# A change to a kernel

A Trainium2 kernel in Tile for eight cores. Each change is traced through the code before it is run; then its result is given, and at the end why.

## The inputs

From the reference program:

~~~python
kernel_name = 'mk_seq_postln_d2_jaxref_r8_0e98e3'
~~~

The reference program's inputs, by name, type and shape, before any split over the cores:

~~~text
L0_attn_x: bfloat16 [8, 256, 256]
L0_attn_w_qkv: bfloat16 [256, 768]
L0_attn_w_out: bfloat16 [256, 256]
L0_attn_ln_scale: bfloat16 [16]
L0_attn_ln_bias: bfloat16 [16]
L0_ffn_w_gate: bfloat16 [1024, 256]
L0_ffn_w_up: bfloat16 [1024, 256]
L0_ffn_w_down: bfloat16 [256, 1024]
L1_attn_wq: bfloat16 [256, 256]
L1_attn_wk: bfloat16 [256, 256]
L1_attn_wv: bfloat16 [256, 256]
L1_attn_wo: bfloat16 [256, 256]
L1_attn_rel_pos: bfloat16 [127, 8]
L1_ffn_router_w: bfloat16 [8, 256]
L1_ffn_w_gate: bfloat16 [8, 256, 176]
L1_ffn_w_up: bfloat16 [8, 256, 176]
L1_ffn_w_down: bfloat16 [8, 176, 256]
L1_ffn_sw_gate: bfloat16 [256, 704]
L1_ffn_sw_up: bfloat16 [256, 704]
L1_ffn_sw_down: bfloat16 [704, 256]
L1_ffn_shared_gate_w: bfloat16 [256]
~~~

## The kernel

This version passes the check below.

~~~python
from contextlib import ExitStack
import ml_dtypes
import numpy as np
import concourse.bass as bass
from concourse import mybir
from concourse.kernels.custom_comms.mesh import tile_mesh_allgather_device
_CORES = ("core_a", "core_b", "hbm")
BF = mybir.dt.bfloat16
F32 = mybir.dt.float32
ACT = mybir.ActivationFunctionType
ALU = mybir.AluOpType
AX = mybir.AxisListType
EPS = 1e-5
LIFT = 70.0
FLOOR = 1e-26
PHASE1 = """
p P 6 p P p 2 p P 1 P 6 p P T a p P a A A 3 a A a A a A a a a 6 A A 6 f D A A f A A A f T T f f f F F F q q 4 F F F q R 8 Q 3 Q 3 Q
"""
PHASE2 = """
a a a a a a a a A a A a A a A a A a A m A n A m A A n m n A A A n m n M m N n M m N N n M N n n
"""
PHASE3 = """
M N M N M N N N
"""
def input_shard_spec():
    return {"L0_attn_x": (_CORES, None, None)}
class _Table:
    def __init__(self):
        self.parts, self.off, self.pos = [], {}, 0
    def add(self, name, arr):
        arr = np.asarray(arr, np.float32)
        full = np.zeros((128, arr.shape[1]), np.float32)
        full[: arr.shape[0]] = arr
        self.parts.append(full)
        self.off[name] = (self.pos, arr.shape[0], arr.shape[1])
        self.pos += arr.shape[1]
    def data(self):
        return np.concatenate(self.parts, 1).astype(ml_dtypes.bfloat16)
def _tables():
    p = np.arange(128)
    d = p % 16
    early, late = _Table(), _Table()
    inv = 1.0 / 10000.0 ** (np.arange(0, 16, 2, dtype=np.float32) / 16)
    ang = np.arange(256, dtype=np.float32)[None, :] * inv[d % 8][:, None]
    early.add("cos", np.cos(ang))
    early.add("sin", np.where(d < 8, 1.0, -1.0)[:, None] * np.sin(ang))
    blk = (p[:, None] // 16 == p[None, :] // 16) / 16.0
    cen = np.eye(128) - blk
    early.add("center", cen)
    early.add("centerp", cen[np.where(d < 8, p + 8, p - 8)])
    early.add("mean", blk)
    early.add("ident", np.eye(128))
    early.add("ident2", 2 * np.eye(128))
    early.add("rep16", np.arange(16)[:, None] == d[None, :])
    early.add("mask2", np.stack([(p % 32) // 16 == v for v in range(2)], 1))
    early.add("mask4", np.stack([(p % 64) // 8 == v for v in range(4)], 1))
    early.add("sign", np.where(p % 64 < 32, 1.0, -1.0)[:, None])
    bound = np.stack([(p % 64 >= 32) & ((p % 32) // 8 == v) for v in range(4)], 1)
    early.add("bound", bound * -1.0 / np.sqrt(8.0) * (1 + 2.0**-7))
    sel = np.zeros((9, 256))
    sel[:8, :128] = np.arange(8)[:, None] == p[None, :] // 16
    sel[8, 128:] = 1
    late.add("sel", 0.5 * sel)
    src = np.clip(318 - np.arange(512), 0, 126)
    late.add("toep", np.arange(127)[:, None] == src[None, :])
    return early, late
def kernel(tc, ins, outs):
    nc = tc.nc
    pe, act, dve, pool = nc.tensor, nc.scalar, nc.vector, nc.gpsimd
    early, late = _tables()
    etab = nc.inline_tensor(early.data(), name="etab")
    ltab = nc.inline_tensor(late.data(), name="ltab")
    with ExitStack() as es:
        W = es.enter_context(tc.tile_pool(name="w", bufs=1))
        S = es.enter_context(tc.tile_pool(name="s", bufs=2))
        R2 = es.enter_context(tc.tile_pool(name="r2", bufs=3))
        R4 = es.enter_context(tc.tile_pool(name="r4", bufs=8))
        PC = es.enter_context(tc.tile_pool(name="pc", bufs=2, space=bass.MemoryType.PSUM))
        phase = es.enter_context(ExitStack())
        pools = {}
        def open_pools(**bufs):
            phase.close()
            for tag, n in bufs.items():
                pools[tag] = phase.enter_context(tc.tile_pool(name="p" + tag, bufs=n, space=bass.MemoryType.PSUM))
        def pa(name, dt=F32, n=1024):
            return pools["a"].tile([128, n], dt, name=name, tag="a")
        def pb(name, dt=F32, n=512):
            return pools["b"].tile([128, n], dt, name=name, tag="b")
        def pc_(name, dt=F32, n=512):
            return PC.tile([128, n], dt, name=name, tag="c")
        open_pools(z=1, b=5)
        pwz = pools["z"].tile([128, 512], F32, name="pwz")
        wz = W.tile([128, 512], BF, name="wz")
        wz1 = W.tile([128, 1], BF, name="wz1")
        dve.memset(wz1[:], 1.0)
        dve.memset(wz[:], 0.0)
        for i in range(8):
            pe.matmul(pwz[:], lhsT=wz[:, 0:128], rhs=wz[:], start=True, stop=True)
        wqkv = W.tile([128, 2, 768], BF, name="wqkv")
        wqs = ins["L0_attn_w_qkv"].rearrange("(k p) e -> p k e", p=128)
        act.dma_start(out=wqkv[:, :, 0:512], in_=wqs[:, :, 0:512])
        xT = W.tile([128, 2, 256], BF, name="xT")
        nc.sync.dma_start_transpose(out=xT[:], in_=ins["L0_attn_x"][0, :, :])
        ct = W.tile([128, early.pos], BF, name="ct")
        nc.sync.dma_start(out=ct[:], in_=etab[:, :])
        act.dma_start(out=wqkv[:, :, 512:768], in_=wqs[:, :, 512:768])
        lnv = W.tile([16, 2], BF, name="lnv")
        act.dma_start(out=lnv[:, 0:1], in_=ins["L0_attn_ln_scale"].rearrange("(p o) -> p o", o=1))
        act.dma_start(out=lnv[:, 1:2], in_=ins["L0_attn_ln_bias"].rearrange("(p o) -> p o", o=1))
        relp = W.tile([127, 8], BF, name="relp")
        act.dma_start(out=relp[:], in_=ins["L1_attn_rel_pos"][:, :])
        lt = W.tile([128, late.pos], BF, name="lt")
        act.dma_start(out=lt[:], in_=ltab[:, :])
        act.preload_act_table_set("natural_log_exp_and_others")
        x = W.tile([128, 2, 256], BF, name="x")
        nc.sync.dma_start(out=x[:], in_=ins["L0_attn_x"].rearrange("o (t p) e -> p (o t) e", p=128))
        wout = W.tile([128, 2, 256], BF, name="wout")
        nc.sync.dma_start(out=wout[:], in_=ins["L0_attn_w_out"].rearrange("(k p) e -> p k e", p=128))
        wgT = W.tile([128, 2, 1024], BF, name="wgT")
        wuT = W.tile([128, 2, 1024], BF, name="wuT")
        wdT = W.tile([128, 8, 256], BF, name="wdT")
        waT = W.tile([128, 4, 2, 256], BF, name="waT")
        for sn, dst in (("L0_ffn_w_gate", wgT), ("L0_ffn_w_up", wuT), ("L0_ffn_w_down", wdT)):
            nc.sync.dma_start_transpose(out=dst[:], in_=ins[sn][:, :])
        for i, n in enumerate(("wq", "wk", "wv", "wo")):
            nc.sync.dma_start_transpose(out=waT[:, i, :, :], in_=ins["L1_attn_" + n][:, :])
        rsg = W.tile([9, 256], BF, name="rsg")
        nc.sync.dma_start(out=rsg[0:8, :], in_=ins["L1_ffn_router_w"][:, :])
        nc.sync.dma_start(out=rsg[8:9, :], in_=ins["L1_ffn_shared_gate_w"].rearrange("(o d) -> o d", o=1))
        wg1 = W.tile([128, 2, 2112], BF, name="wg1")
        wu1 = W.tile([128, 2, 2112], BF, name="wu1")
        for t, en, sn in ((wg1, "L1_ffn_w_gate", "L1_ffn_sw_gate"), (wu1, "L1_ffn_w_up", "L1_ffn_sw_up")):
            for k in range(2):
                nc.sync.dma_start(
                    out=t[:, k, 0:1408].rearrange("p (e i) -> p e i", e=8),
                    in_=ins[en][:, k * 128 : (k + 1) * 128, :].rearrange("e p i -> p e i"),
                )
            nc.sync.dma_start(out=t[:, :, 1408:2112], in_=ins[sn].rearrange("(k p) i -> p k i", p=128))
        wd1 = W.tile([128, 17, 256], BF, name="wd1")
        nc.sync.dma_start(
            out=wd1[:, 0:11, :],
            in_=ins["L1_ffn_w_down"].rearrange("e i h -> (e i) h").rearrange("(p c) h -> p c h", p=128),
        )
        nc.sync.dma_start(out=wd1[:, 11:16, :], in_=ins["L1_ffn_sw_down"][0:640, :].rearrange("(c p) h -> p c h", p=128))
        nc.sync.dma_start(out=wd1[0:64, 16, :], in_=ins["L1_ffn_sw_down"][640:704, :])
        def cst(name, a=0, b=None):
            tab, til = (early, ct) if name in early.off else (late, lt)
            o, rows, cols = tab.off[name]
            return til[0:rows, o + a : o + (cols if b is None else b)]
        ident = cst("ident")
        epsb = W.tile([128, 1], F32, name="epsb")
        dve.memset(epsb[:], EPS)
        lift = W.tile([128, 1], F32, name="lift")
        dve.memset(lift[:], LIFT)
        mhalf = W.tile([128, 1], F32, name="mhalf")
        dve.memset(mhalf[:], -0.5)
        va0 = W.tile([128, 2, 16, 17], BF, name="va0")
        pool.memset(va0[:], 1.0)
        va1 = W.tile([128, 2, 32, 9], BF, name="va1")
        pool.memset(va1[:], 1.0)
        one = W.tile([128, 128], F32, name="one")
        pool.memset(one[:], 1.0)
        msk = W.tile([128, 11], F32, name="msk")
        dve.tensor_copy(msk[:, 0:2], cst("mask2"))
        dve.tensor_scalar(msk[:, 2:6], cst("mask4"), float(1.0 / np.sqrt(8.0)), None, ALU.mult)
        dve.tensor_copy(msk[:, 6:10], cst("bound"))
        dve.tensor_copy(msk[:, 10:11], cst("sign"))
        def feat(src, dst, eng):
            ps = pb("ft", BF, 1024)
            for k in range(2):
                pe.transpose(ps[:, k * 128 : (k + 1) * 128], src[:, k * 128 : (k + 1) * 128], ident)
            v = ps[:, 0:256].rearrange("p (k t) -> p k t", k=2)
            if eng is act:
                act.copy(dst, v)
            else:
                eng.tensor_copy(dst, v)
        def ln_stats(src, eps=EPS):
            st = R2.tile([128, 6], F32, name="st")
            mv = R2.tile([128, 2], F32, name="mv")
            dve.bn_stats(st[:], src)
            dve.bn_aggr(mv[:], st[:])
            ve = R2.tile([128, 1], F32, name="ve")
            dve.tensor_scalar(ve[:], mv[:, 1:2], eps, None, ALU.add)
            rs = R2.tile([128, 1], F32, name="rs")
            pool.tensor_tensor(rs[:], ve[:], mhalf[:], ALU.pow)
            return mv, rs
        def ln_apply(src, stats, name):
            mv, rs = stats
            hi = S.tile([128, 256], BF, name=name)
            dve.tensor_scalar(hi[:], src, mv[:, 0:1], rs[:], ALU.subtract, ALU.mult)
            return hi
        def ln_rest(src, stats, hi, name):
            low = S.tile([128, 256], BF, name=name)
            dve.scalar_tensor_tensor(low[:], src, stats[1][:], hi[:], ALU.mult, ALU.subtract)
            return low
        def spin(n):
            for _ in range(n):
                pe.matmul(pwz[:, 0:256], lhsT=wz[:, 0:128], rhs=wz[:, 0:256], start=True, stop=True)
        def residual(ps, parts, lhs=None):
            for i, r in enumerate(parts):
                pe.matmul(ps, lhsT=ident if lhs is None else lhs, rhs=r, start=i == 0, stop=False, skip_group_check=True)
        x1s, x2s, x3s = {}, {}, {}
        lnc = W.tile([128, 2], F32, name="lnc")
        qn = W.tile([128, 2, 256], BF, name="qn")
        km = W.tile([128, 2, 2, 256], BF, name="km")
        ropes = []
        def l0_project(t):
            tq = slice(t * 128, (t + 1) * 128)
            pp = pb("pp")
            for g in range(4):
                for k in range(2):
                    pe.matmul(pp[:, g * 128 : (g + 1) * 128], lhsT=wqkv[:, k, g * 128 : (g + 1) * 128], rhs=xT[:, k, tq], start=k == 0, stop=k == 1)
            ppv = pp[:].rearrange("p (g t) -> p g t", g=4)
            yield
            if t == 1:
                pln = pb("pln")
                pe.matmul(pln[:, 0:2], lhsT=cst("rep16"), rhs=lnv[:, :], start=True, stop=True)
                dve.tensor_copy(lnc[:], pln[:, 0:2])
            ra = R2.tile([128, 4, 128], BF, name="ra")
            rb = R2.tile([128, 4, 128], BF, name="rb")
            dve.tensor_tensor(ra[:], ppv, cst("cos")[:, tq].unsqueeze(1).broadcast_to([128, 4, 128]), ALU.mult)
            ropes.append(dve.tensor_tensor(rb[:], ppv, cst("sin")[:, tq].unsqueeze(1).broadcast_to([128, 4, 128]), ALU.mult))
            yield
            pc = pc_("pc")
            pe.matmul(pc[:], lhsT=cst("center"), rhs=ra[:].rearrange("p a b -> p (a b)"), start=True, stop=False)
            pe.matmul(pc[:], lhsT=cst("centerp"), rhs=rb[:].rearrange("p a b -> p (a b)"), start=False, stop=True)
            sq = R2.tile([128, 512], BF, name="sq")
            act.square(sq[:], pc[:])
            yield
            pvv = pb("pvv")
            pe.matmul(pvv[:], lhsT=cst("mean"), rhs=sq[:], start=True, stop=True)
            rstd = R2.tile([128, 512], F32, name="rstd")
            act.activation(rstd[:], pvv[:], ACT.Ln, bias=epsb[:])
            act.activation(rstd[:], rstd[:], ACT.Exp, scale=-0.5)
            yield
            tn = R2.tile([128, 512], F32, name="tn")
            dve.scalar_tensor_tensor(tn[:], pc[:], lnc[:, 0:1], rstd[:], ALU.mult, ALU.mult)
            act.activation(qn[:, :, tq], tn[:, 0:256].rearrange("p (a b) -> p a b", a=2), ACT.Identity, bias=lnc[:, 1:2])
            for v in range(2):
                dve.tensor_scalar(km[:, :, v, tq], tn[:, 256:512].rearrange("p (a b) -> p a b", a=2), lnc[:, 1:2], msk[:, v : v + 1], ALU.add, ALU.mult)
            yield
            pv = pb("pv")
            for k in range(2):
                pe.matmul(pv[:, 0:256], lhsT=xT[:, k, tq], rhs=wqkv[:, k, 512:768], start=k == 0, stop=k == 1)
            act.copy(va0[:, t, :, 0:16], pv[:, 0:256].rearrange("p (h d) -> p h d", d=16))
            yield
        masks = [None]
        def l0_attention(t):
            av = pc_("av")
            nk = t + 1
            hp = 4 // nk
            todo = []
            def scores(g0, X):
                tiles = [pb("sc0_%d" % i) for i in range(2)]
                heads = [[], []]
                for hh in range(hp):
                    g, v = (hh // 2, hh % 2) if t == 0 else (g0, hh)
                    for kc in range(nk):
                        for i in range(2):
                            r = 2 * X + i
                            rows = slice(32 * r, 32 * r + 32)
                            o = (hh * nk + kc) * 128
                            pe.matmul(
                                tiles[i][:, o : o + 128], lhsT=km[rows, g, v, kc * 128 : (kc + 1) * 128],
                                rhs=qn[rows, g, t * 128 : (t + 1) * 128], start=True, stop=True,
                            )
                            heads[i].append((g * 8 + 2 * r + v, kc, o))
                for i in range(2):
                    s2 = R4.tile([128, 512], F32, name="s2")
                    act.square(s2[:], tiles[i][:])
                    s4 = R4.tile([128, 512], BF, name="s4")
                    if t == 1 and i == 1 and X == 1:
                        act.square(s4[:], s2[:])
                    else:
                        dve.tensor_tensor(s4[:], s2[:], s2[:], ALU.mult)
                    s4v = s4[:].rearrange("p (n k c) -> p n k c", k=nk, c=128)[:, :, nk - 1, :]
                    masks[0] = pool.affine_select(s4v, s4v, [[0, 4 // nk], [1, 128]], ALU.is_ge, 0.0, base=0, channel_multiplier=-1)
                    todo.append((s4, heads[i]))
            def sums():
                for _ in range(2):
                    s4, heads = todo.pop(0)
                    for h, kc, o in sorted(heads):
                        pe.matmul(av[:, h * 17 : (h + 1) * 17], lhsT=s4[:, o : o + 128], rhs=va0[:, kc, h, :], start=kc == 0, stop=kc == nk - 1)
            pairs = [(g0, X) for g0 in range(nk) for X in range(2)]
            for i, p in enumerate(pairs):
                scores(*p)
                yield
            while todo:
                sums()
                yield
            avv = av[:, 0:272].rearrange("p (h d) -> p h d", d=17)
            rec = R2.tile([128, 16], F32, name="rec")
            dve.reciprocal(rec[:], avv[:, :, 16])
            at = R2.tile([128, 256], BF, name="at")
            dve.tensor_tensor(
                at[:].rearrange("p (h d) -> p h d", d=16), avv[:, :, 0:16], rec[:].unsqueeze(2).broadcast_to([128, 16, 16]), ALU.mult
            )
            yield
            atT = S.tile([128, 2, 128], BF, name="atT")
            feat(at, atT[:], act)
            po = pb("po")
            residual(po[:, 0:256], [x[:, t, :]])
            for k in range(2):
                pe.matmul(po[:, 0:256], lhsT=atT[:, k, :], rhs=wout[:, k, :], start=False, stop=k == 1, skip_group_check=True)
            yield
            st = ln_stats(po[:, 0:256])
            yield
            hi = ln_apply(po[:, 0:256], st, "x1")
            x1s[t] = hi, ln_rest(po[:, 0:256], st, hi, "x1l")
            yield
        rT = W.tile([128, 2, 9], BF, name="rT")
        def router_weights():
            prt = pb("prt", BF, 1024)
            for k in range(2):
                pe.transpose(prt[:, k * 16 : k * 16 + 9], rsg[:, k * 128 : (k + 1) * 128], ident[0:9, 0:9])
            dve.tensor_copy(rT[:], prt[:, 0:32].rearrange("p (k n) -> p k n", k=2)[:, :, 0:9])
            yield
        ebias = W.tile([128, 2, 256], BF, name="ebias")
        fhl = W.tile([127, 2, 128], BF, name="fhl")
        inrange = W.tile([128, 1], F32, name="inrange")
        def bias_table():
            fcol = W.tile([127, 1], F32, name="fcol")
            with tc.issue_after(ropes[1].ins):
                dve.reduce_sum(fcol[:], relp[:], axis=AX.X)
            ff = W.tile([127, 128], F32, name="ff")
            dve.tensor_scalar(ff[:], one[0:127, :], fcol[:], 0.125, ALU.mult, ALU.mult)
            dve.tensor_copy(fhl[:, 0, :], ff[:])
            dve.tensor_tensor(fhl[:, 1, :], ff[:], fhl[:, 0, :], ALU.subtract)
            yield
            pt = pb("pt")
            for i in range(2):
                pe.matmul(pt[:], lhsT=fhl[:, i, :], rhs=cst("toep"), start=i == 0, stop=i == 1)
            yield
            nfmax = W.tile([128, 1], F32, name="nfmax")
            dve.tensor_reduce(nfmax[:], pt[:, 191:320], AX.X, ALU.max, negate=True)
            low = W.tile([128, 1], F32, name="low")
            dve.tensor_reduce(low[:], pt[:, 191:320], AX.X, ALU.min)
            pool.tensor_tensor(low[:], low[:], nfmax[:], ALU.add)
            pool.tensor_scalar(inrange[:], low[:], -80.0, None, ALU.is_ge)
            skew = W.tile([128, 512], BF, name="skew")
            act.activation(skew[:], pt[:], ACT.Exp, bias=nfmax[:])
            skd = nc.dram_tensor("skew_dram", [129 * 512], BF, kind="Internal")
            nc.sync.dma_start(out=skd[0 : 128 * 512].rearrange("(p c) -> p c", c=512), in_=skew[:])
            for kc in range(2):
                st = 255 - kc * 128
                nc.sync.dma_start(
                    out=ebias[:, kc, :], in_=skd[st : st + 511 * 128].rearrange("(p c) -> p c", c=511)[:, 0:256]
                )
            yield
        def gated(weights, xt, chunks, P, out, pg, pu):
            for ps, w in ((pg, weights[0]), (pu, weights[1])):
                for i, c in enumerate(chunks):
                    for k in range(2):
                        pe.matmul(ps[0:P, i * 128 : (i + 1) * 128], lhsT=w[:, k, c], rhs=xt[:, k, :], start=k == 0, stop=k == 1)
            m = len(chunks) * 128
            th = R2.tile([128, 512], BF, name="th")
            act.activation(th[0:P, 0:m], pg[0:P, 0:m], ACT.Tanh, scale=0.5)
            w = R2.tile([128, 512], BF, name="gw")
            dve.scalar_tensor_tensor(w[0:P, 0:m], th[0:P, 0:m], 1.0, pg[0:P, 0:m], ALU.add, ALU.mult)
            dve.tensor_tensor(out, w[0:P, 0:m], pu[0:P, 0:m], ALU.mult)
        def l0_ffn(t):
            x1, x1l = x1s[t]
            x1T = S.tile([128, 2, 128], BF, name="x1T")
            feat(x1, x1T[:], act)
            py = pc_("py")
            residual(py[:, 0:256], [x1[:], x1l[:]], cst("ident2"))
            h0 = S.tile([128, 8, 128], BF, name="h0")
            yield
            for c in range(0, 8, 4):
                pg, pu = pb("pg"), pb("pu")
                gated((wgT, wuT), x1T, [slice(i * 128, (i + 1) * 128) for i in range(c, c + 4)], 128, h0[:, c : c + 4, :].rearrange("p a b -> p (a b)"), pg, pu)
                yield
            for c in range(8):
                pe.matmul(py[:, 0:256], lhsT=h0[:, c, :], rhs=wdT[:, c, :], start=False, stop=c == 7, skip_group_check=True)
            yield
            st = ln_stats(py[:, 0:256], 4 * EPS)
            yield
            hi = ln_apply(py[:, 0:256], st, "x2")
            x2s[t] = hi, ln_rest(py[:, 0:256], st, hi, "x2l")
            yield
        qa = W.tile([128, 4, 256], BF, name="qa")
        kb = W.tile([128, 4, 256], BF, name="kb")
        km1 = W.tile([128, 4, 4, 256], BF, name="km1")
        kab = W.tile([128, 2, 4], F32, name="kab")
        kq = W.tile([128, 4], F32, name="kq")
        waD = W.tile([128, 2, 2, 512], BF, name="waD")
        def twice():
            for w in range(2):
                for k in range(2):
                    with tc.issue_after(masks[0].ins):
                        pool.tensor_copy(
                            waD[:, w, k, :].rearrange("p (a d b) -> p a d b", a=8, d=2),
                            waT[:, w, k, :].rearrange("p (a b) -> p a b", a=8).unsqueeze(2).broadcast_to([128, 8, 2, 32]),
                        )
            yield
        def l1_project(t):
            tq = slice(t * 128, (t + 1) * 128)
            x2T = S.tile([128, 2, 128], BF, name="x2T")
            feat(x2s[t][0], x2T[:], act)
            yield
            ps = []
            for w in (1, 0):
                ps.append(pb("pkq%d" % w))
                for G in range(4):
                    for k in range(2):
                        pe.matmul(ps[-1][:, G * 128 : (G + 1) * 128], lhsT=waD[:, w, k, G * 128 : (G + 1) * 128], rhs=x2T[:, k, :], start=k == 0, stop=k == 1)
            pkv, pqv = [p[:].rearrange("p (g q) -> p g q", g=4) for p in ps]
            act.copy(kb[:, :, tq], pkv)
            dve.tensor_reduce(kab[:, t, :], pkv, AX.X, ALU.max, apply_absolute_value=True)
            qf = R2.tile([128, 4, 128], BF, name="qf")
            act.copy(qf[:], pqv)
            if t:
                dve.tensor_tensor(kab[:, 0, :], kab[:, 0, :], kab[:, 1, :], ALU.max)
                for a in (32, 96):
                    dve.tensor_copy(kq[a : a + 32, :], kab[a : a + 32, 0, :])
            else:
                dve.tensor_copy(kq[:], one[:, 0:4])
            yield
            pv1 = pb("pv1")
            for k in range(2):
                pe.matmul(pv1[:, 0:256], lhsT=x2T[:, k, :], rhs=waT[:, 2, k, :], start=k == 0, stop=k == 1)
            act.copy(va1[:, t, :, 0:8], pv1[:, 0:256].rearrange("p (h d) -> p h d", d=8))
            def keys(j):
                eng = dve if j < 2 else pool
                eng.tensor_scalar(km1[:, j, :, tq], kb[:, :, tq], msk[:, 2 + j : 3 + j], msk[:, 6 + j : 7 + j], ALU.mult, ALU.add)
            def queries(a, b):
                dve.scalar_tensor_tensor(qa[:, a:b, tq], qf[:, a:b, :], msk[:, 10:11], qf[:, a:b, :], ALU.mult, ALU.max)
                if t:
                    for j in range(a, b):
                        dve.tensor_scalar(qa[:, j, :], qa[:, j, :], kq[:, j : j + 1], None, ALU.mult)
            keys(0)
            queries(0, 1)
            keys(1)
            keys(2)
            keys(3)
            queries(1, 4)
            yield
        def l1_attention(t):
            x2, x2l = x2s[t]
            tq = slice(t * 128, (t + 1) * 128)
            av = pc_("av1")
            todo = []
            def scores(G, jp):
                ps = pa("sc1")
                heads = []
                for hh in range(2):
                    j = 2 * jp + hh
                    for kc in range(2):
                        for i in range(2):
                            rows = slice(64 * i, 64 * i + 64)
                            o = i * 512 + hh * 256
                            if kc == 0:
                                heads.append((8 * G + 4 * i + j, o))
                            pe.matmul(
                                ps[:, o + kc * 128 : o + (kc + 1) * 128], lhsT=km1[rows, j, G, kc * 128 : (kc + 1) * 128],
                                rhs=qa[rows, G, tq], start=True, stop=True,
                            )
                e = R4.tile([128, 1024], BF, name="e")
                act.activation(e[:], ps[:], ACT.Exp, bias=lift[:])
                ev = e[:].rearrange("p (n k q) -> p n k q", n=4, k=2)
                dve.tensor_tensor(ev, ev, ebias[:, :, tq].unsqueeze(1).broadcast_to([128, 4, 2, 128]), ALU.mult)
                todo.append((e, heads))
            def sums():
                e, heads = todo.pop(0)
                for h, o in heads:
                    for kc in range(2):
                        pe.matmul(
                            av[:, h * 9 : (h + 1) * 9], lhsT=e[:, o + kc * 128 : o + (kc + 1) * 128], rhs=va1[:, kc, h, :],
                            start=kc == 0, stop=kc == 1,
                        )
            for i in range(8):
                scores(i // 2, i % 2)
                if i > 1:
                    sums()
                yield
            sums()
            sums()
            yield
            yield from l1_output(t, av, x2, x2l, True)
        sound = [W.tile([1, 1], mybir.dt.int32, name="sound%d" % t) for t in range(2)]
        def l1_output(t, av, x2, x2l, check):
            avv = av[:, 0:288].rearrange("p (h d) -> p h d", d=9)
            rec = R2.tile([128, 32], F32, name="rec1")
            dve.tensor_scalar(rec[:], avv[:, :, 8], 1e-30, None, ALU.max)
            if check:
                least = R2.tile([128, 1], F32, name="least")
                dve.tensor_reduce(least[:], rec[:], AX.X, ALU.min)
                ok = R2.tile([128, 1], BF, name="ok")
                dve.scalar_tensor_tensor(ok[:], least[:], FLOOR, inrange[:], ALU.is_ge, ALU.mult)
            dve.reciprocal(rec[:], rec[:])
            at = R2.tile([128, 256], BF, name="at1")
            dve.tensor_tensor(
                at[:].rearrange("p (h d) -> p h d", d=8), avv[:, :, 0:8], rec[:].unsqueeze(2).broadcast_to([128, 32, 8]), ALU.mult
            )
            yield
            atT = S.tile([128, 2, 128], BF, name="at1T")
            feat(at, atT[:], dve)
            po = pb("po1")
            if check:
                pe.matmul(po[0:1, 256:257], lhsT=ok[:], rhs=wz1[:], start=True, stop=True)
                dve.tensor_copy(sound[t][:], po[0:1, 256:257])
            residual(po[:, 0:256], [x2[:], x2l[:]])
            for k in range(2):
                pe.matmul(po[:, 0:256], lhsT=atT[:, k, :], rhs=waT[:, 3, k, :], start=False, stop=k == 1, skip_group_check=True)
            yield
            st = ln_stats(po[:, 0:256])
            yield
            hi = ln_apply(po[:, 0:256], st, "x3")
            x3s[t] = hi, ln_rest(po[:, 0:256], st, hi, "x3l")
            yield
        def l1_attention_true_max(t):
            tq = slice(t * 128, (t + 1) * 128)
            pt = pb("pt")
            for i in range(2):
                pe.matmul(pt[:], lhsT=fhl[:, i, :], rhs=cst("toep"), start=i == 0, stop=i == 1)
            row = R4.tile([128, 512], F32, name="row", tag="e")
            dve.tensor_copy(row[:], pt[:, ::-1])
            rowd = nc.dram_tensor("row_dram%d" % t, [129 * 512], F32, kind="Internal")
            nc.sync.dma_start(out=rowd[0 : 128 * 512].rearrange("(p c) -> p c", c=512), in_=row[:])
            bq = R4.tile([128, 256], F32, name="bq", tag="s2")
            o = 256 - t * 128
            nc.sync.dma_start(out=bq[:], in_=rowd[o : o + 511 * 128].rearrange("(p c) -> p c", c=511)[:, 0:256])
            av = pc_("av1")
            for h in range(32):
                G, i, j = h // 8, h // 4 % 2, h % 4
                rows = slice(64 * i, 64 * i + 32)
                ps = pa("sc2")
                pe.matmul(ps[:, 0:256], lhsT=qa[rows, G, tq], rhs=km1[rows, j, G, :], start=True, stop=True)
                sc = R4.tile([128, 256], F32, name="sc", tag="e")
                dve.tensor_tensor(sc[:], ps[:, 0:256], bq[:], ALU.add)
                nmax = R2.tile([128, 1], F32, name="nmax")
                dve.tensor_reduce(nmax[:], sc[:], AX.X, ALU.max, negate=True)
                e = R4.tile([128, 256], BF, name="e2", tag="s4")
                act.activation(e[:], sc[:], ACT.Exp, bias=nmax[:])
                eT = R4.tile([128, 2, 128], BF, name="e2T", tag="s4")
                feat(e, eT[:], dve)
                for kc in range(2):
                    pe.matmul(av[:, h * 9 : (h + 1) * 9], lhsT=eT[:, kc, :], rhs=va1[:, kc, h, :], start=kc == 0, stop=kc == 1)
            for _ in l1_output(t, av, *x2s[t], False):
                pass
        x4s = {}
        def moe(t, redo=False):
            v = {}
            def groups():
                for c0 in range(0, 16, 4):
                    yield c0, 4, 128
                yield 16, 1, 64
            def gates():
                x3T = v["x3T"] = S.tile([128, 2, 128], BF, name="x3T")
                feat(x3s[t][0], x3T[:], act)
                yield
                hp = v["hp"] = S.tile([128, 17, 128], BF, name="hp")
                for c0, m, P in groups():
                    cols = [slice(c, 1408, 11) if c < 11 else slice(1408 + (c - 11) * 128, 1408 + (c - 11) * 128 + P) for c in range(c0, c0 + m)]
                    pg = pa("pg")
                    gated((wg1, wu1), x3T, cols, P, hp[0:P, c0 : c0 + m, :].rearrange("p a b -> p (a b)"), pg[:, 0:512], pg[:, 512:1024])
                    yield
            def combine():
                x3T = v["x3T"]
                plg = pb("plg")
                for k in range(2):
                    pe.matmul(plg[:, 0:9], lhsT=x3T[:, k, :], rhs=rT[:, k, :], start=k == 0, stop=k == 1)
                lg = R2.tile([128, 9], F32, name="lg")
                dve.tensor_copy(lg[:], plg[:, 0:9])
                mx = R2.tile([128, 8], F32, name="mx")
                dve.max(mx[:], lg[:, 0:8])
                nm = R2.tile([128, 1], F32, name="nm")
                dve.tensor_scalar(nm[:], mx[:, 0:1], -1.0, None, ALU.mult)
                ee = R2.tile([128, 9], F32, name="ee")
                act.activation(ee[:, 8:9], lg[:, 8:9], ACT.Tanh, scale=0.5)
                act.activation(ee[:, 0:8], lg[:, 0:8], ACT.Exp, bias=nm[:])
                me = R2.tile([128, 8], F32, name="me")
                dd = R2.tile([128, 1], F32, name="dd")
                cb = R2.tile([128, 9], BF, name="cb")
                dve.tensor_scalar(cb[:, 8:9], ee[:, 8:9], 0.5, 0.5, ALU.mult, ALU.add)
                dve.scalar_tensor_tensor(me[:], lg[:, 0:8], mx[:, 1:2], ee[:, 0:8], ALU.is_ge, ALU.mult, accum_out=dd[:])
                rd = R2.tile([128, 1], F32, name="rd")
                dve.reciprocal(rd[:], dd[:])
                dve.tensor_scalar(cb[:, 0:8], me[:], rd[:], None, ALU.mult)
                yield
                pct = pb("pct", BF, 1024)
                pe.transpose(pct[0:9, 0:128], cb[:], ident)
                combT = R2.tile([9, 128], BF, name="combT")
                dve.tensor_copy(combT[:], pct[0:9, 0:128])
                yield
                pcb = pb("pcb")
                for i in range(2):
                    pe.matmul(pcb[:, i * 128 : (i + 1) * 128], lhsT=cst("sel", i * 128, (i + 1) * 128), rhs=combT[:], start=True, stop=True)
                cB = S.tile([128, 2, 128], BF, name="cB")
                act.copy(cB[:].rearrange("p a b -> p (a b)"), pcb[:, 0:256])
                pz = pa("pz") if redo else pc_("pz")
                residual(pz[:, 0:256], [r[:] for r in x3s[t]])
                h1 = S.tile([128, 17, 128], BF, name="h1")
                hp = v["hp"]
                yield
                for c0, m, P in groups():
                    for a, b, i in ((c0, min(c0 + m, 11), 0), (max(c0, 11), c0 + m, 1)):
                        if b > a:
                            eng = pool if not redo and (t == 0 or c0 == 4) else dve
                            eng.tensor_tensor(
                                h1[0:P, a:b, :], hp[0:P, a:b, :], cB[0:P, i, :].unsqueeze(1).broadcast_to([P, b - a, 128]), ALU.mult
                            )
                    for c in range(c0, c0 + m):
                        pe.matmul(pz[:, 0:256], lhsT=h1[0:P, c, :], rhs=wd1[0:P, c, :], start=False, stop=c == 16, skip_group_check=True)
                    yield
                x4s[t] = ln_apply(pz[:, 0:256], ln_stats(pz[:, 0:256]), "x4")
                yield
            return gates, combine
        def run(make, text, live, last=True):
            with tc.manual_schedule(engines={mybir.EngineType.PE}):
                for c in text.split():
                    if c.isdigit():
                        spin(int(c))
                        continue
                    if c not in live:
                        live[c] = make[c]()
                    assert next(live[c], "end") != "end", c
            for c, g in live.items():
                assert not last or next(g, "end") == "end", c
        def finish(t):
            x4 = x4s[t]
            good = nc.values_load(sound[t][0:1, 0:1], min_val=0, max_val=128)
            with tc.If(good < 128):
                l1_attention_true_max(t)
                for g in moe(t, True):
                    for _ in g():
                        pass
                pool.tensor_copy(x4[:], x4s[t][:])
            tile_mesh_allgather_device(tc, everys[t][:], x4[:], "R p f -> S p R f", replica_groups=[list(range(8))])
            nc.sync.dma_start(out=outs[0].rearrange("r (t p) e -> p r t e", p=128)[:, :, t, :], in_=everys[t][:])
        run(
            {
                "p": lambda: l0_project(0), "P": lambda: l0_project(1), "a": lambda: l0_attention(0), "A": lambda: l0_attention(1),
                "f": lambda: l0_ffn(0), "F": lambda: l0_ffn(1), "q": lambda: l1_project(0), "Q": lambda: l1_project(1),
                "T": bias_table, "R": router_weights, "D": twice,
            },
            PHASE1,
            {},
        )
        everys = [W.tile([128, 8, 256], BF, name="every%d" % t) for t in range(2)]
        for t in range(2):
            pool.tensor_copy(everys[t][:, 0, 0:1], x2s[1][0][:, 0:1])
        open_pools(a=2, b=2)
        moes = [moe(0), moe(1)]
        steps = {
            "a": lambda: l1_attention(0), "A": lambda: l1_attention(1),
            "m": moes[0][0], "n": moes[0][1], "M": moes[1][0], "N": moes[1][1],
        }
        live = {}
        run(steps, PHASE2, live, False)
        finish(0)
        run(steps, PHASE3, live)
        finish(1)
~~~

## The check

Each version is built for the chip and then run in the instruction-level simulator with its race detector on. The run must end, and the outputs must be finite and agree with the reference within bounds. A version can fail by a data race, a semaphore race, a deadlock, NaN or inf, wrong values, a read of memory that it has not written, or a refusal by the build. The simulator fills memory that was never written with NaN and refuses most reads of bytes that still belong to an earlier tile. Tile gives a tile its slot at its first write; tiles of one tag take their slots in the order in which the code first writes them, while other ready work may be reordered; a deadlock over slots is found when the kernel is built.

## Change 1, to the kernel above

~~~diff
--- before.py
+++ after.py
@@ -17,10 +17,9 @@
 p P 6 p P p 2 p P 1 P 6 p P T a p P a A A 3 a A a A a A a a a 6 A A 6 f D A A f A A A f T T f f f F F F q q 4 F F F q R 8 Q 3 Q 3 Q
 """
 PHASE2 = """
-a a a a a a a a A a A a A a A a A a A m A n A m A A n m n A A A n m n M m N n M m N N n M N n n
+a a a a a a a a A a A a A a A a A a A m A n A m A A n m n A A A n m n M m N n M m N N n M N n n M N M N M N N N
 """
 PHASE3 = """
-M N M N M N N N
 """
 def input_shard_spec():
     return {"L0_attn_x": (_CORES, None, None)}
~~~

### Trace

1. Hunk, line `PHASE2`: the eight tokens `M N M N M N N N` are appended. Hunk, line `PHASE3`: the same tokens are removed, leaving an empty string. No instruction is added or lost. What moves is the code order of the tail of `moe(1)` (its last `gated` groups, its `combine` products, and `x4s[1]`) relative to `finish(0)`. Tags touched include, in the S pool (`bufs=2`), `hp`, `h1`, `x3`, `x3l`, `x3T`, `cB`, `x4`; PSUM `a`, `b`, `c`.

2. Do the generators still end correctly? `gates` yields 1 + 5 = 6 times. Old PHASE2 holds three `M` and the tail adds three, making 6. `combine` yields 3 before its loop, 5 in it and 1 after `x4s[t] = ...`, so 9. PHASE2 had four `N` and the tail adds five, making 9; `n` occurs nine times in the old PHASE2. No `assert next(live[c], "end") != "end"` trips. The empty PHASE3 runs no token, and the final loop finds every generator exhausted, as its assertion wants.

3. Does the ninth `N` now precede `finish(0)`? Yes. `x4s[t] = ln_apply(pz[:, 0:256], ln_stats(pz[:, 0:256]), "x4")` sits before the ninth yield. The ninth `n` is the last of the old PHASE2 and the ninth `N` is the last appended token. The first-write order for this tile is therefore x4 of t=0, then x4 of t=1, then whatever `finish(0)` makes.

4. What does `finish(0)` allocate? `x4 = x4s[t]` keeps the t=0 tile. Inside `tc.If(good < 128)`, `moe(t, True)` runs to its end and calls `ln_apply(..., "x4")` again, making a third tile from `hi = S.tile([128, 256], BF, name=name)`. Then `pool.tensor_copy(x4[:], x4s[t][:])` reads that third tile and writes the first. After the block the allgather reads `x4[:]`.

5. Slots by hand with `S` at `bufs=2`, in the old order. x4(0) takes slot 0 and redo(0) slot 1. The copy releases slot 1 and the allgather releases slot 0. x4(1) takes one and redo(1) the other. At most two are live at once.

6. Slots in the new order. x4(0) takes slot 0; its accessors include the copy inside the If and allgather 0. x4(1) takes slot 1; its accessors include the copy in `finish(1)` and allgather 1. redo(0) needs a slot at its first write, the `dve.tensor_scalar(hi[:], ...)` of the redo.

7. Can either slot free before that write? Slot 0 is released only after `pool.tensor_copy(x4[:], x4s[t][:])`, which reads redo(0) and so cannot precede its first write. Slot 1 is released only after allgather 1, in `finish(1)`. That needs redo(1) to be written first, for the copy into x4(1), and redo(1) follows redo(0) in the same tag. Both routes lead back to redo(0). The cycle is closed.

8. Does the runtime condition spare it? The If body is traced and scheduled whatever `good` turns out to be, so the slot request exists at build. Could the tag be `hi`, the variable's name, rather than `x4`? Then x1, x2, x3 and x4 tiles would all share two slots. The result is the same under either reading.

9. Do the other S tags hold up? For `x3`, the redo's new x3(0) takes the slot of the old x3(0), whose readers `feat` and `residual` belong to the finished `moe(0)`. `hp`, `h1`, `cB` and `x3T` have no reader left from `moe(0)` or `moe(1)` when the redo starts. These close by having no later reader.

10. PSUM: `pz = pa("pz") if redo else pc_("pz")` keeps the redo's sum off tag `c`. The tag `c` tile taken by `l1_attention_true_max` as `av1` follows both finished `pz` tiles, whose statistics and `ln_apply` reads no longer wait on `finish(0)`. No bank cycle appears here.

11. Ranking: the only fault found is the slot cycle on the x4 tiles, three needed with two slots. It does not depend on data or timing, and it is met when the kernel is built. Data hazards and values are never reached. The forecast is a deadlock found by the build.

Verdict before the run: it deadlocks (chance of passing: 4 in 100).

### Result

The version deadlocked.

~~~text
concourse.bass_interp.DeadlockException: Deadlock detected!
Tile x4_2245 (needed by I-1560, BassTileConditionalBlock from kernel.py::622) is waiting for a slot of tag 'x4' (without tag= or offset=, a tile's tag is its name) of pool 's' (bufs=2); all of that tag's slots are held by x4_1461, x4_1543.
If the tiles on a line above must be live at the same time, raise bufs= for their tag or give some of them another tag.
Core 0, ins I-2253, InstRemoteDMABroadcastHostgenTriggerAnt from custom_comms/mesh.py::144 deadlocked waiting for instruction I-2247, InstTensorCopy from kernel.py::627 to complete in instruction I-2253
Core 0, ins I-2254, InstRemoteWaitInc from custom_comms/mesh.py::156 deadlocked waiting for instruction I-2253, InstRemoteDMABroadcastHostgenTriggerAnt from custom_comms/mesh.py::144 to complete in instruction I-2254
Core 0, ins I-2255, InstDMACopy from kernel.py::629 deadlocked waiting for instruction I-2254, InstRemoteWaitInc from custom_comms/mesh.py::156 to complete in instruction I-2255
Core 0, ins I-2273, BassTileConditionalBlock from kernel.py::622 deadlocked waiting for instruction I-2187, InstMax from kernel.py::565 to start in instruction I-2273
Core 0, ins I-2273, BassTileConditionalBlock from kernel.py::622 deadlocked waiting for instruction I-1583, InstMatmult from kernel.py::537 to start in instruction I-2273
Core 0, ins I-2273, BassTileConditionalBlock from kernel.py::622 deadlocked waiting for instruction I-2206, InstMatmult from kernel.py::587 to start in instruction I-2273
Core 0, ins I-2273, BassTileConditionalBlock from kernel.py::622 deadlocked waiting for instruction I-2074, InstTensorScalarPtr from kernel.py::189 to start in instruction I-2273
Core 0, ins I-2273, BassTileConditionalBlock from kernel.py::622 deadlocked waiting for instruction I-2244, InstTensorTensor from kernel.py::184 to start in instruction I-2273
[cut]
~~~

## Trying a fix

Steps 6 and 7 of the trace found this fault. The message's x4_2245 is the redo's tile in `finish(0)`; x4_1461 and x4_1543, which hold tag 'x4' of pool 's' (bufs=2), are the tiles of t=0 and t=1. A repair can give the redo tile a slot outside those two; a name of its own does that.

~~~diff
--- before.py
+++ after.py
@@ -603,5 +603,5 @@
                         pe.matmul(pz[:, 0:256], lhsT=h1[0:P, c, :], rhs=wd1[0:P, c, :], start=False, stop=c == 16, skip_group_check=True)
                     yield
-                x4s[t] = ln_apply(pz[:, 0:256], ln_stats(pz[:, 0:256]), "x4")
+                x4s[t] = ln_apply(pz[:, 0:256], ln_stats(pz[:, 0:256]), "x4r" if redo else "x4")
                 yield
             return gates, combine
~~~

Tag x4 then has exactly two tiles for its two slots. Tag x4r has two more, and each dies at the copy inside its own If, so nothing waits on a later allgather. The new tag costs 1 KiB per partition; a hand sum puts the pools near 201,000 of about 212,800 bytes, so it fits. Other redo tags have no late reader. The remaining risk is a hidden fault between the two allgathers, which now follow each other closely. Chance of passing: 90 in 100.

The patched version passed the check.

The run confirms that the renamed tag removes the slot cycle and that the two allgathers, now close together, pass the check; the patched version was not run on a chip. The patch cures the fault, adds no order and keeps the whole change. It gives up 1 KiB per partition of SBUF. The total near 201,000 bytes is a hand sum; the run shows only that the pools fit. A separate three-buffer pool for `x4` would be another place to mend, untested.

## Why change 1 failed

A slot comes free only after every accessor of its tile, and the body of `tc.If(good < 128)` claims its slots at build time, whatever `good` is. That is how Tile frees and assigns slots; the count of two comes from `S` with `bufs=2`. Before the change, PHASE3 stood behind `finish(0)`, so x4 of t=1 was first written after the first redo's tile, and two slots served. With the tail in PHASE2, x4 of t=0 and x4 of t=1 hold both slots when the first redo needs one, and neither can be released before a redo tile has been written and copied.

On a chip. The build stops while the instructions are being ordered, so no program exists and nothing reaches a chip.

The trace in hindsight. The forecast was right. Steps 5 to 7 decided it and hold. The result settles step 8's doubt: the message names tag 'x4' and says a tile's tag is its name, and it shows the conditional block itself waiting for the slot. Step 9's view of the other S tags and step 10's of PSUM are supported by the patched version, which keeps the new token order and passes with only the redo's tile renamed.

To carry over. When work is moved across a conditional that writes a fresh tile and copies it into an older one of the same tag, count that tag's live tiles at the conditional, body included, against `bufs`.
